# A change to a kernel

A Trainium2 kernel in Tile. Each change is traced through the code before it is run; then its result is given, and at the end why.

## The reference

~~~python
import numpy as np
import jax
import jax.numpy as jnp
def _softmax(x, axis=-1):
    return jax.nn.softmax(x, axis=axis)
def _gelu(x):
    return jax.nn.gelu(x, approximate=True)
def _silu(x):
    return jax.nn.silu(x)
def _sigmoid(x):
    return jax.nn.sigmoid(x)
def _layernorm(x, axis=-1, eps=1e-05):
    m = jnp.mean(x, axis=axis, keepdims=True)
    v = jnp.var(x, axis=axis, keepdims=True)
    return (x - m) / jnp.sqrt(v + eps)
def _scatter_add(tgt, idx, src, axis=0):
    return tgt.at[idx].add(src)
def _segment_sum(src, seg, n):
    return jax.ops.segment_sum(src, seg, n)
kernel_name = 'mk_adaln_ffn_d1_seqx_r2_a35757'
def setup_inputs(seed: int=0):
    np.random.seed(seed)
    _w = jnp.asarray
    def _rec_inputs():
        import jax
        import jax.numpy as jnp
        _rk = jax.random.key(seed)
        x = 0.5 + 0.2887 * jax.random.normal(jax.random.fold_in(_rk, 1), (8, 1024, 512), jnp.float32)
        _lenS = 1024 - jax.random.randint(jax.random.fold_in(_rk, 7), (8,), 0, max(1, 1024 // 4) + 1, jnp.int32)
        _lenS2 = 1024 - jax.random.randint(jax.random.fold_in(_rk, 8), (8,), 0, max(1, 1024 // 4) + 1, jnp.int32)
        condB_zX = jax.random.uniform(jax.random.fold_in(_rk, 11), (8,), jnp.float32, 0.0, 0.983423)
        condB_zY = jax.random.uniform(jax.random.fold_in(_rk, 12), (8,), jnp.float32, 0.0, 0.979075)
        condB_zR = jax.random.uniform(jax.random.fold_in(_rk, 13), (8,), jnp.float32, 0.0, 0.9968)
        return (x, condB_zX, condB_zY, condB_zR)
    x, condB_zX, condB_zY, condB_zR = _rec_inputs()
    def _L0_cond_setup():
        import jax, jax.numpy as jnp
        import numpy as np
        key = jax.random.key(seed)
        k1, k2, k3, k4 = jax.random.split(key, 4)
        B, H, W = (64, 512, 512)
        return {'y': jax.random.uniform(k1, (B, H, W), dtype=jnp.float32), 'zX': jax.random.uniform(k2, (B, 1), dtype=jnp.float32), 'zY': jax.random.uniform(k3, (B, 1), dtype=jnp.float32), 'zR': jax.random.uniform(k4, (B, 1), dtype=jnp.float32), 'dx': 1, 'dy': 1}
    _L0_cond_all = _L0_cond_setup()
    _L0_cond_in = {k: v for k, v in _L0_cond_all.items() if k in ()}
    del _L0_cond_all
    def _L0_ffn_setup():
        import jax, jax.numpy as jnp
        import numpy as np
        LORA_DIM = 16
        LORA_TOKEN_INDEX = 1
        B, S, D, H = (4, 1024, 512, 2048)
        key = jax.random.key(seed)
        ks = jax.random.split(key, 6)
        x = jax.random.normal(ks[0], (B, S, D), dtype=jnp.float32)
        W1 = jax.random.normal(ks[1], (H, D), dtype=jnp.float32) * 0.02
        b1 = jnp.zeros((H,), dtype=jnp.float32)
        W2 = jax.random.normal(ks[2], (D, H), dtype=jnp.float32) * 0.02
        b2 = jnp.zeros((D,), dtype=jnp.float32)
        scale = jnp.asarray(0.001, dtype=jnp.float32)
        return {'x': x, 'W1': W1, 'b1': b1, 'W2': W2, 'b2': b2, 'scale': scale}
    _L0_ffn_all = _L0_ffn_setup()
    _L0_ffn_in = {k: v for k, v in _L0_ffn_all.items() if k in ('W1', 'b1', 'W2', 'b2', 'scale')}
    del _L0_ffn_all
    return {'x': x, 'condB_zX': condB_zX, 'condB_zY': condB_zY, 'condB_zR': condB_zR, 'L0_ffn_W1': _L0_ffn_in['W1'], 'L0_ffn_b1': _L0_ffn_in['b1'], 'L0_ffn_W2': _L0_ffn_in['W2'], 'L0_ffn_b2': _L0_ffn_in['b2'], 'L0_ffn_scale': _L0_ffn_in['scale']}
def reference(x, condB_zX, condB_zY, condB_zR, L0_ffn_W1, L0_ffn_b1, L0_ffn_W2, L0_ffn_b2, L0_ffn_scale):
    import jax
    import jax.numpy as jnp
    def _L0_cond_ref(y, zX, zY, zR, dx, dy):
        import jax, jax.numpy as jnp
        import numpy as np
        yp_x = jnp.pad(y, ((0, 0), (0, 0), (1, 1)), mode='reflect')
        lap_x = (yp_x[:, :, :-2] - 2.0 * y + yp_x[:, :, 2:]) / (dx * dx)
        yp_y = jnp.pad(y, ((0, 0), (1, 1), (0, 0)), mode='reflect')
        lap_y = (yp_y[:, :-2, :] - 2.0 * y + yp_y[:, 2:, :]) / (dy * dy)
        du_dt = zX[:, :, None] * lap_x + zY[:, :, None] * lap_y + zR[:, :, None] * y * (1.0 - y)
        return du_dt
    def _L0_ffn_ref(x, W1, b1, W2, b2, scale):
        import jax, jax.numpy as jnp
        import numpy as np
        LORA_DIM = 16
        LORA_TOKEN_INDEX = 1
        B, S, D, H = (4, 1024, 512, 2048)
        Bx, Sx, Dx = x.shape
        Hx = W1.shape[0]
        lt = jax.lax.dynamic_slice_in_dim(x, LORA_TOKEN_INDEX, LORA_DIM, axis=1)
        even = lt[:, ::2, :]
        odd = lt[:, 1::2, :]
        m1 = (even[:, :4, :, None] * odd[:, :4, None, :]).reshape(Bx, Hx, Dx)
        m2 = (even[:, 4:, :, None] * odd[:, 4:, None, :]).reshape(Bx, Dx, Hx)
        h = jnp.einsum('bsd,hd->bsh', x, W1) + scale * jnp.einsum('bsd,bhd->bsh', x, m1) + b1
        h = jax.nn.gelu(h, approximate=False)
        out = jnp.einsum('bsh,oh->bso', h, W2) + scale * jnp.einsum('bsh,boh->bso', h, m2) + b2
        return out
    x = x + _L0_ffn_ref(_L0_cond_ref(x, condB_zX[:, None], condB_zY[:, None], condB_zR[:, None], 1, 1), L0_ffn_W1, L0_ffn_b1, L0_ffn_W2, L0_ffn_b2, L0_ffn_scale)
    return x
_drawn_inputs = setup_inputs
def setup_inputs(seed=0):
    import zlib
    import numpy as np
    out = dict(_drawn_inputs(seed))
    spreads = {'L0_ffn_b1': (0.0, 0.1), 'L0_ffn_b2': (0.0, 0.1)}
    factors = {'condB_zR': 3.461}
    for name, (base, spread) in spreads.items():
        noise = np.random.default_rng([zlib.crc32(name.encode()), seed]).standard_normal(out[name].shape)
        drawn = base * np.exp(spread * noise) if base else spread * noise
        out[name] = jnp.asarray(drawn.astype(out[name].dtype))
    for name, factor in factors.items():
        out[name] = (out[name] * factor).astype(out[name].dtype)
    return out
~~~

## The kernel

This version passes the check below.

~~~python
from contextlib import ExitStack
import concourse.bass as bass
import concourse.tile as tile
from concourse import mybir
from concourse._compat import with_exitstack
F32 = mybir.dt.float32
F32R = mybir.dt.float32r
AF = mybir.ActivationFunctionType
ALU = mybir.AluOpType
@with_exitstack
def kernel_body(
    ctx: ExitStack,
    tc: tile.TileContext,
    x: bass.AP,
    zx: bass.AP,
    zy: bass.AP,
    zr: bass.AP,
    w1: bass.AP,
    b1: bass.AP,
    w2: bass.AP,
    b2: bass.AP,
    scale: bass.AP,
    out: bass.AP,
):
    nc = tc.nc
    P = 128
    NB, S, D = x.shape
    H = w1.shape[0]
    NQ = H // D
    NT = 8 * NQ
    LA = 2
    const = ctx.enter_context(tc.tile_pool(name="const", bufs=1))
    xin = ctx.enter_context(tc.tile_pool(name="xin", bufs=1))
    tmp = ctx.enter_context(tc.tile_pool(name="tmp", bufs=6))
    stg = ctx.enter_context(tc.tile_pool(name="stg", bufs=5))
    ytp = ctx.enter_context(tc.tile_pool(name="ytp", bufs=2))
    ring = ctx.enter_context(tc.tile_pool(name="ring", bufs=4))
    gp = ctx.enter_context(tc.tile_pool(name="gp", bufs=3))
    ep = ctx.enter_context(tc.tile_pool(name="ep", bufs=2))
    accp = ctx.enter_context(tc.tile_pool(name="accp", bufs=2))
    ps_h = ctx.enter_context(tc.tile_pool(name="ps_h", bufs=4, space=bass.MemoryType.PSUM))
    ps_o = ctx.enter_context(tc.tile_pool(name="ps_o", bufs=1, space=bass.MemoryType.PSUM))
    w1b = const.tile([P, 4, NQ, 4, P], F32, name="w1b")
    w2b = const.tile([P, NQ, 4, D], F32, name="w2b")
    b2bc = const.tile([P, D], F32, name="b2bc")
    b1t = const.tile([P, 32], F32, name="b1t")
    zxs = const.tile([P, NB], F32, name="zxs")
    zys = const.tile([P, NB], F32, name="zys")
    zrs = const.tile([P, NB], F32, name="zrs")
    nzr = const.tile([P, NB], F32, name="nzr")
    k0s = const.tile([P, NB], F32, name="k0s")
    scl = const.tile([P, 1], F32, name="scl")
    xt = x.tensor
    ot = out.tensor
    def bcast(ap, n):
        return bass.AP(ap.tensor, 0, [[0, P], [1, n]])
    xtiles = {}
    def load_x(b, blk):
        X = xin.tile([P, 18, 130], F32, name="X")
        xtiles[b, blk] = X
        for g in range(4):
            c0 = 1 if g == 0 else 0
            c1 = 129 if g == 3 else 130
            col = 128 * g - 1 + c0
            lo, hi = 32 * g, 32 * g + 32
            row = S * b + 512 * blk - 1
            def src(r, npart, nrow, s0=0):
                off = (row + 16 * s0 + r) * D + col
                return bass.AP(xt, off, [[16 * D, npart], [D, nrow], [1, c1 - c0]])
            if b == 0 and blk == 0:
                nc.sync.dma_start(X[lo:hi, 1:18, c0:c1], src(1, 32, 17))
                nc.sync.dma_start(X[lo + 1 : hi, 0:1, c0:c1], src(0, 31, 1, 1))
            elif b == NB - 1 and blk == 1:
                nc.sync.dma_start(X[lo:hi, 0:17, c0:c1], src(0, 32, 17))
                nc.sync.dma_start(X[lo : hi - 1, 17:18, c0:c1], src(17, 31, 1))
            else:
                nc.sync.dma_start(X[lo:hi, :, c0:c1], src(0, 32, 18))
            if blk == 0:
                nc.gpsimd.tensor_copy(X[lo : lo + 1, 0, c0:c1], X[lo : lo + 1, 2, c0:c1])
            else:
                nc.sync.dma_start(
                    X[hi - 1 : hi, 17:18, c0:c1],
                    bass.AP(xt, (S * b + S - 2) * D + col, [[D, 1], [D, 1], [1, c1 - c0]]),
                )
        nc.gpsimd.tensor_copy(X[0:32, :, 0:1], X[0:32, :, 2:3])
        nc.gpsimd.tensor_copy(X[96:128, :, 129:130], X[96:128, :, 127:128])
    acc = {}
    def load_acc(b, blk):
        A = accp.tile([P, 4, D], F32, name="A")
        acc[b, blk] = A
        for jl in range(4):
            nc.sync.dma_start(
                A[32 * jl : 32 * jl + 32, :, :],
                bass.AP(xt, (S * b + 512 * blk + jl) * D, [[16 * D, 32], [4 * D, 4], [1, D]]),
            )
        for n in range(4):
            nc.gpsimd.tensor_tensor(A[:, n, :], A[:, n, :], b2bc, ALU.add)
    def store_acc(b, blk):
        A = acc.pop((b, blk))
        for jl in range(4):
            nc.sync.dma_start(
                bass.AP(ot, (S * b + 512 * blk + jl) * D, [[16 * D, 32], [4 * D, 4], [1, D]]),
                A[32 * jl : 32 * jl + 32, :, :],
            )
    def prep_w(q):
        A = accp.tile([P, 16, P], F32, name="A")
        B = accp.tile([P, 16, P], F32, name="A")
        for g in range(4):
            gs_ = slice(32 * g, 32 * g + 32)
            nc.sync.dma_start(
                A[gs_], bass.AP(w1.tensor, q * D * D + P * g, [[D, 32], [32 * D, 16], [1, P]])
            )
        for g in range(4):
            gs_ = slice(32 * g, 32 * g + 32)
            nc.sync.dma_start(
                B[gs_], bass.AP(w2.tensor, q * D + P * g, [[H, 32], [32 * H, 16], [1, P]])
            )
        for k in range(4):
            nc.vector.transpose(
                w1b[:, :, q, :, 32 * k : 32 * k + 32].rearrange("p d h c -> p h d c"),
                A[:, 4 * k : 4 * k + 4, :].rearrange("p h (d c) -> p h d c", d=4),
            )
        for k in range(4):
            nc.vector.transpose(
                w2b[:, q, :, P * k : P * k + P].rearrange("p f (k s) -> p k f s", k=4),
                B[:, 4 * k : 4 * k + 4, :].rearrange("p k (f c) -> p k f c", f=4),
            )
    stash = {}
    osc = {}
    stage = {}
    def chunk(b, blk, n):
        X = xtiles[b, blk]
        r = 4 * n + 1
        xc = X[:, r : r + 4, 1:129]
        ta = tmp.tile([P, 4, P], F32, name="t")
        tb = tmp.tile([P, 4, P], F32, name="t")
        tcc = tmp.tile([P, 4, P], F32, name="t")
        y = tmp.tile([P, 4, P], F32, name="t")
        nc.scalar.activation(
            tcc, xc, AF.Identity, bias=k0s[:, b : b + 1], scale=nzr[:, b : b + 1]
        )
        nc.vector.tensor_tensor(ta, X[:, r : r + 4, 0:128], X[:, r : r + 4, 2:130], ALU.add)
        nc.vector.tensor_tensor(
            tb, X[:, r - 1 : r + 3, 1:129], X[:, r + 1 : r + 5, 1:129], ALU.add
        )
        nc.vector.tensor_tensor(tcc, tcc, xc, ALU.mult)
        nc.vector.scalar_tensor_tensor(ta, ta, zxs[:, b : b + 1], tcc, ALU.mult, ALU.add)
        nc.vector.scalar_tensor_tensor(y, tb, zys[:, b : b + 1], ta, ALU.mult, ALU.add)
        st = stg.tile([P, 4, P], F32, name="st")
        stage[b, blk, n] = st
        nc.vector.transpose(
            st.rearrange("p f (j s) -> p j f s", j=4), y.rearrange("p j (f c) -> p j f c", f=4)
        )
        if blk == 0:
            if n == 0:
                stash[b] = ep.tile([P, 8, P], F32, name="stash")
                osc[b] = ep.tile([P, 4, 8], F32, name="osc")
            nc.scalar.activation(
                stash[b][:, 2 * n : 2 * n + 2, :], y[:, 1:4:2, :], AF.Copy, scale=scl[:, 0:1]
            )
            o = osc[b]
            if n == 0:
                nc.scalar.copy(o[:, :, 0:1], st[:, :, 64:65])
                nc.scalar.copy(o[:, :, 7:8], st[:, :, 1:2])
            else:
                nc.scalar.copy(o[:, :, 2 * n - 1 : 2 * n + 1], st[:, :, 0:65:64])
    yt = {}
    def split_y(b, blk, n):
        if n == 0:
            yt[b, blk] = (
                ytp.tile([P, 4, 512], F32R, name="yhi"),
                ytp.tile([P, 4, 512], F32R, name="ylo"),
            )
        yh, yl = yt[b, blk]
        st = stage.pop((b, blk, n))
        cs = slice(128 * n, 128 * n + 128)
        nc.scalar.copy(yh[:, :, cs], st)
        nc.vector.tensor_tensor(yl[:, :, cs], st, yh[:, :, cs].bitcast(F32), ALU.subtract)
    evs = {}
    def bcast_e(b, q):
        e1 = ep.tile([P, 4, P], F32, name="e1")
        e2 = ep.tile([P, 4, P], F32, name="e2")
        evs[b, q] = (e1, e2)
        sv = stash[b]
        for g in range(4):
            cs = slice(32 * g, 32 * g + 32)
            nc.gpsimd.partition_broadcast(
                e1[:, :, cs], sv[32 * g : 32 * g + 1, q, :].rearrange("p (f c) -> p f c", f=4)
            )
            nc.gpsimd.partition_broadcast(e2[:, :, cs], sv[32 * g : 32 * g + 1, 4:8, q::4])
    w1e = {}
    w2e = {}
    def split_w(name, eff):
        hi = ring.tile([P, 4, P], F32R, name=name + "h")
        lo = ring.tile([P, 4, P], F32R, name=name + "l")
        nc.scalar.copy(hi, eff)
        nc.vector.tensor_tensor(lo, eff, hi.bitcast(F32), ALU.subtract)
        return hi, lo
    def fold1(b, q, f):
        e1 = evs[b, q][0]
        o = osc[b]
        eff = tmp.tile([P, 4, P], F32, name="t")
        for fd in range(4):
            nc.vector.scalar_tensor_tensor(
                eff[:, fd, :], e1[:, f, :], o[:, fd, q : q + 1], w1b[:, fd, q, f, :],
                ALU.mult, ALU.add,
            )
        w1e[b, q, f] = split_w("w1", eff)
    def fold2(b, q, f):
        e2 = evs[b, q][1]
        o = osc[b]
        eff = tmp.tile([P, 4, P], F32, name="t")
        for t in range(4):
            nc.vector.scalar_tensor_tensor(
                eff[:, t, :], e2[:, t, :], o[:, f, 4 + t : 5 + t], w2b[:, q, f, P * t : P * t + P],
                ALU.mult, ALU.add,
            )
        w2e[b, q, f] = split_w("w2", eff)
    gs = {}
    def where(i):
        b, s = divmod(i, NT)
        return b, s // 8, (s // 4) % 2, s % 4
    def mm1(i):
        b, q, blk, f = where(i)
        wh, wl = w1e[b, q, f]
        yh, yl = yt[b, blk]
        h = ps_h.tile([P, 512], F32, name="h")
        for fd in range(4):
            for k, (w, y) in enumerate(((wh, yh), (wh, yl), (wl, yh))):
                nc.tensor.matmul(
                    h, w[:, fd, :], y[:, fd, :], start=fd == 0 and k == 0, stop=fd == 3 and k == 2
                )
        g = tmp.tile([P, 512], F32, name="t")
        gh = gp.tile([P, 512], F32R, name="gh")
        gl = gp.tile([P, 512], F32R, name="gl")
        nc.scalar.activation(g, h, AF.Gelu, bias=b1t[:, 4 * q + f : 4 * q + f + 1])
        nc.scalar.copy(gh, g)
        nc.vector.tensor_tensor(gl, g, gh.bitcast(F32), ALU.subtract)
        gs[i] = (gh, gl)
    pso = {}
    def mm2(i):
        b, q, blk, f = where(i)
        wh, wl = (w.rearrange("p t o -> p (t o)") for w in w2e[b, q, f])
        gh, gl = gs.pop(i)
        for n in range(4):
            if f == 0:
                pso[n] = ps_o.tile([P, D], F32, name=f"o{n}")
            cs = slice(128 * n, 128 * n + 128)
            for k, (g, w) in enumerate(((gh, wh), (gh, wl), (gl, wh))):
                nc.tensor.matmul(
                    pso[n], g[:, cs], w, start=f == 0 and k == 0, stop=f == 3 and k == 2
                )
        if f == 3:
            A = acc[b, blk]
            for n in range(4):
                nc.vector.tensor_tensor(A[:, n, :], pso[n], A[:, n, :], ALU.add)
            if q == NQ - 1:
                store_acc(b, blk)
    ev = {}
    def at(step, fn, *a):
        ev.setdefault(step, []).append((fn, a))
    first = -40
    for b in range(NB):
        B = NT * b
        if b == 0:
            for n in range(4):
                at(-26 + n, chunk, 0, 0, n)
            for n in range(4):
                at(-10, split_y, 0, 0, n)
            at(-12, bcast_e, 0, 0)
            for f in range(4):
                at(-8 + f, fold1, 0, 0, f)
                at(-8 + f, fold2, 0, 0, f)
        else:
            at(B - 28, load_x, b, 0)
            for n, s in enumerate((22, 21, 14, 13)):
                at(B - s, chunk, b, 0, n)
            for n in range(4):
                at(B - 5, split_y, b, 0, n)
        at(B - 12, load_x, b, 1)
        for n, s in enumerate((6, 5, 4, 3)):
            at(B - s, chunk, b, 1, n)
            at(B - (2, 2, 1, 0)[n], split_y, b, 1, n)
        for q in range(NQ):
            Q = B + 8 * q
            if Q == 0:
                continue
            at(Q - 6, bcast_e, b, q)
            for f in range(4):
                at(Q - 4 + f, fold1, b, q, f)
                at(Q - 2 + f, fold2, b, q, f)
        for blk in range(2):
            at(B + 4 * blk, load_acc, b, blk)
    for q in range(1, NQ):
        at(q - 4, prep_w, q)
    for dst, src in ((zxs, zx), (zys, zy), (zrs, zr)):
        nc.scalar.dma_start(dst, bcast(src, NB))
    nc.scalar.dma_start(scl, bcast(scale, 1))
    load_x(0, 0)
    nc.vector.tensor_scalar(nzr, zrs, -1.0, None, ALU.mult)
    nc.vector.scalar_tensor_tensor(k0s, zxs, -2.0, zrs, ALU.mult, ALU.add)
    nc.vector.scalar_tensor_tensor(k0s, zys, -2.0, k0s, ALU.mult, ALU.add)
    prep_w(0)
    b1r = const.tile([P, 32], F32, name="b1r")
    nc.gpsimd.memset(b1r, 0.0)
    for g in range(4):
        for q in range(NQ):
            lo = 32 * g + 4 * q
            nc.gpsimd.dma_start(
                b1r[lo : lo + 4, :],
                bass.AP(b1.tensor, D * q + P * g, [[32, 4], [1, 32]]),
            )
    nc.vector.transpose(b1t, b1r)
    nc.scalar.dma_start(b2bc, bcast(b2, D))
    N = NB * NT
    for i in range(first, N):
        if 0 <= i + LA < N:
            mm1(i + LA)
        if i >= 0:
            mm2(i)
        for fn, a in ev.get(i, ()):
            fn(*a)
_INS = [
    "x", "condB_zX", "condB_zY", "condB_zR",
    "L0_ffn_W1", "L0_ffn_b1", "L0_ffn_W2", "L0_ffn_b2", "L0_ffn_scale",
]
_OUTS = [((8, 1024, 512), "float32")]
def kernel(**inputs):
    import numpy as _np
    import concourse.bacc as _bacc
    import concourse.tile as _tile
    from concourse import mybir as _mybir
    from concourse.bass_utils import run_bass_kernel_spmd as _run
    nc = _bacc.Bacc("TRN2", target_bir_lowering=False, num_devices=1)
    arrays, args = {}, []
    for name in _INS:
        a = _np.ascontiguousarray(inputs[name])
        if a.ndim == 0:
            a = a.reshape(1)
        arrays[f"in_{name}_dram"] = a
        args.append(nc.dram_tensor(f"in_{name}_dram", a.shape, _mybir.dt.from_np(a.dtype), kind="ExternalInput").ap())
    for i, (shape, dtype) in enumerate(_OUTS):
        dt = _mybir.dt.from_np(_np.dtype(dtype))
        args.append(nc.dram_tensor(f"out_{i}_dram", shape, dt, kind="ExternalOutput").ap())
    with _tile.TileContext(nc) as tc:
        kernel_body(tc, *args)
    r = _run(nc, [arrays], core_ids=[0])
    got = tuple(r.results[0][f"out_{i}_dram"] for i in range(len(_OUTS)))
    return got[0]
~~~

## The check

Each version is built for the chip and then run in the instruction-level simulator with its race detector on. The run must end, and the outputs must be finite and agree with the reference within bounds. A version can fail by a data race, a semaphore race, a deadlock, NaN or inf, wrong values, a read of memory that it has not written, or a refusal by the build. The simulator fills memory that was never written with NaN and refuses most reads of bytes that still belong to an earlier tile. Tile gives a tile its slot at its first write; tiles of one tag take their slots in the order in which the code first writes them, while other ready work may be reordered; a deadlock over slots is found when the kernel is built.

## Change 1, to the kernel above

~~~diff
--- before.py
+++ after.py
@@ -3,6 +3,7 @@
 import concourse.tile as tile
 from concourse import mybir
 from concourse._compat import with_exitstack
+from concourse.masks import make_identity
 F32 = mybir.dt.float32
 F32R = mybir.dt.float32r
 AF = mybir.ActivationFunctionType
@@ -28,22 +29,39 @@
     H = w1.shape[0]
     NQ = H // D
     NT = 8 * NQ
-    LA = 2
+    LA = 3
+    ACTF = {1:1,2:1}
+    F1 = LA + 2
+    F2 = 3
+    FA = 2,3
+    FB = 2,3
+    X1 = (-1,0,1,2)
+    WE = 0
+    W1 = -1
+    W2 = 0
+    R23 = (0, 1)
+    CW = 4
+    EB = 7
+    CH0 = (22, 20, 18, 16)
+    CH1 = (10, 6, 3, 1)
+    SP0 = (5, 5, 5, 5)
+    SP1 = (2, 2, 1, 0)
     const = ctx.enter_context(tc.tile_pool(name="const", bufs=1))
     xin = ctx.enter_context(tc.tile_pool(name="xin", bufs=1))
-    tmp = ctx.enter_context(tc.tile_pool(name="tmp", bufs=6))
+    tmp = ctx.enter_context(tc.tile_pool(name="tmp", bufs=4))
     stg = ctx.enter_context(tc.tile_pool(name="stg", bufs=5))
     ytp = ctx.enter_context(tc.tile_pool(name="ytp", bufs=2))
     ring = ctx.enter_context(tc.tile_pool(name="ring", bufs=4))
-    gp = ctx.enter_context(tc.tile_pool(name="gp", bufs=3))
+    gp = ctx.enter_context(tc.tile_pool(name="gp", bufs=4))
     ep = ctx.enter_context(tc.tile_pool(name="ep", bufs=2))
     accp = ctx.enter_context(tc.tile_pool(name="accp", bufs=2))
     ps_h = ctx.enter_context(tc.tile_pool(name="ps_h", bufs=4, space=bass.MemoryType.PSUM))
     ps_o = ctx.enter_context(tc.tile_pool(name="ps_o", bufs=1, space=bass.MemoryType.PSUM))
-    w1b = const.tile([P, 4, NQ, 4, P], F32, name="w1b")
+    w1b = const.tile([P, NQ, 4, D], F32, name="w1b")
     w2b = const.tile([P, NQ, 4, D], F32, name="w2b")
+    ident = const.tile([P, P], F32, name="ident")
     b2bc = const.tile([P, D], F32, name="b2bc")
-    b1t = const.tile([P, 32], F32, name="b1t")
+    b1t = const.tile([P, NQ, 4], F32, name="b1t")
     zxs = const.tile([P, NB], F32, name="zxs")
     zys = const.tile([P, NB], F32, name="zys")
     zrs = const.tile([P, NB], F32, name="zrs")
@@ -55,35 +73,43 @@
     def bcast(ap, n):
         return bass.AP(ap.tensor, 0, [[0, P], [1, n]])
     xtiles = {}
-    def load_x(b, blk):
-        X = xin.tile([P, 18, 130], F32, name="X")
+    def load_x(b, blk, X=None, cuts=(0, 18), eng=nc.gpsimd):
+        if X is None:
+            X = xin.tile([P, 18, 130], F32, name="X")
         xtiles[b, blk] = X
-        for g in range(4):
-            c0 = 1 if g == 0 else 0
-            c1 = 129 if g == 3 else 130
-            col = 128 * g - 1 + c0
-            lo, hi = 32 * g, 32 * g + 32
-            row = S * b + 512 * blk - 1
-            def src(r, npart, nrow, s0=0):
-                off = (row + 16 * s0 + r) * D + col
-                return bass.AP(xt, off, [[16 * D, npart], [D, nrow], [1, c1 - c0]])
-            if b == 0 and blk == 0:
-                nc.sync.dma_start(X[lo:hi, 1:18, c0:c1], src(1, 32, 17))
-                nc.sync.dma_start(X[lo + 1 : hi, 0:1, c0:c1], src(0, 31, 1, 1))
-            elif b == NB - 1 and blk == 1:
-                nc.sync.dma_start(X[lo:hi, 0:17, c0:c1], src(0, 32, 17))
-                nc.sync.dma_start(X[lo : hi - 1, 17:18, c0:c1], src(17, 31, 1))
-            else:
-                nc.sync.dma_start(X[lo:hi, :, c0:c1], src(0, 32, 18))
-            if blk == 0:
-                nc.gpsimd.tensor_copy(X[lo : lo + 1, 0, c0:c1], X[lo : lo + 1, 2, c0:c1])
-            else:
-                nc.sync.dma_start(
-                    X[hi - 1 : hi, 17:18, c0:c1],
-                    bass.AP(xt, (S * b + S - 2) * D + col, [[D, 1], [D, 1], [1, c1 - c0]]),
-                )
-        nc.gpsimd.tensor_copy(X[0:32, :, 0:1], X[0:32, :, 2:3])
-        nc.gpsimd.tensor_copy(X[96:128, :, 129:130], X[96:128, :, 127:128])
+        row = S * b + 512 * blk - 1
+        cols = [(1, 130), (0, 130), (0, 130), (0, 129)]
+        def dma(g, s0, s1, r0, r1, at=None):
+            c0, c1 = cols[g]
+            if at is None:
+                at = row + 16 * s0 + r0
+            nc.sync.dma_start(
+                X[32 * g + s0 : 32 * g + s1, r0:r1, c0:c1],
+                bass.AP(
+                    xt, at * D + 128 * g - 1 + c0,
+                    [[16 * D, s1 - s0], [D, r1 - r0], [1, c1 - c0]],
+                ),
+            )
+        move = nc.scalar.copy if eng is nc.scalar else eng.tensor_copy
+        for r0, r1 in zip(cuts[:-1], cuts[1:]):
+            first = b == 0 and blk == 0 and r0 == 0
+            final = b == NB - 1 and blk == 1 and r1 == 18
+            for g in range(4):
+                dma(g, 0, 32, r0 + first, r1 - final)
+            rs = slice(max(r0, 1), min(r1, 17))
+            move(X[0:32, rs, 0:1], X[0:32, rs, 2:3])
+            move(X[96:128, rs, 129:130], X[96:128, rs, 127:128])
+            for g in range(4):
+                if first:
+                    dma(g, 1, 32, 0, 1)
+                if final:
+                    dma(g, 0, 31, 17, 18)
+                if blk == 0 and r0 == 0:
+                    lo = 32 * g
+                    c0, c1 = cols[g]
+                    move(X[lo : lo + 1, 0, c0:c1], X[lo : lo + 1, 2, c0:c1])
+                if blk == 1 and r1 == 18:
+                    dma(g, 31, 32, 17, 18, S * b + S - 2)
     acc = {}
     def load_acc(b, blk):
         A = accp.tile([P, 4, D], F32, name="A")
@@ -95,65 +121,88 @@
             )
         for n in range(4):
             nc.gpsimd.tensor_tensor(A[:, n, :], A[:, n, :], b2bc, ALU.add)
-    def store_acc(b, blk):
-        A = acc.pop((b, blk))
+    def store_acc(b, blk, n0=0, n1=4):
+        A = acc[b, blk]
         for jl in range(4):
             nc.sync.dma_start(
-                bass.AP(ot, (S * b + 512 * blk + jl) * D, [[16 * D, 32], [4 * D, 4], [1, D]]),
-                A[32 * jl : 32 * jl + 32, :, :],
-            )
-    def prep_w(q):
-        A = accp.tile([P, 16, P], F32, name="A")
-        B = accp.tile([P, 16, P], F32, name="A")
-        for g in range(4):
-            gs_ = slice(32 * g, 32 * g + 32)
-            nc.sync.dma_start(
-                A[gs_], bass.AP(w1.tensor, q * D * D + P * g, [[D, 32], [32 * D, 16], [1, P]])
-            )
-        for g in range(4):
-            gs_ = slice(32 * g, 32 * g + 32)
-            nc.sync.dma_start(
-                B[gs_], bass.AP(w2.tensor, q * D + P * g, [[H, 32], [32 * H, 16], [1, P]])
-            )
-        for k in range(4):
-            nc.vector.transpose(
-                w1b[:, :, q, :, 32 * k : 32 * k + 32].rearrange("p d h c -> p h d c"),
-                A[:, 4 * k : 4 * k + 4, :].rearrange("p h (d c) -> p h d c", d=4),
-            )
-        for k in range(4):
-            nc.vector.transpose(
-                w2b[:, q, :, P * k : P * k + P].rearrange("p f (k s) -> p k f s", k=4),
-                B[:, 4 * k : 4 * k + 4, :].rearrange("p k (f c) -> p k f c", f=4),
-            )
+                bass.AP(
+                    ot, (S * b + 512 * blk + 4 * n0 + jl) * D,
+                    [[16 * D, 32], [4 * D, n1 - n0], [1, D]],
+                ),
+                A[32 * jl : 32 * jl + 32, n0:n1, :],
+            )
+    w2n = {}
+    def load_w1(q):
+        nc.sync.dma_start(
+            w1b[:, q, :, :], bass.AP(w1.tensor, q * D * D, [[4 * D, P], [D, 4], [1, D]])
+        )
+    def load_w2(q):
+        w2n[q] = min(q + 1, NQ - 1)
+        nc.sync.dma_start(
+            w2b[:, w2n[q], :, :], bass.AP(w2.tensor, q * D, [[H, P], [P * H, 4], [1, D]])
+        )
+    def turn(pt, srcs):
+        for k, a in enumerate(srcs):
+            nc.tensor.transpose(pt[:, P * k : P * k + P], a, ident)
+    def bank(f, early):
+        if early:
+            return ps_o.tile([P, D], F32, name=f"o{f}")
+        return ps_h.tile([P, 512], F32, name="h")
+    turned = {}
+    def prep_w1(q, f, early=False):
+        turn_w1(q, f, early)
+        copy_w1(q, f)
+    def turn_w1(q, f, early=False):
+        pt = turned[q, f] = bank(f, early)
+        turn(pt, [w1b[:, q, f, k::4] for k in range(4)])
+    def copy_w1(q, f):
+        nc.scalar.copy(w1b[:, q, f, :], turned.pop((q, f)))
+    def prep_w2(q, fs, early=False):
+        pts = [bank(f, early) for f in fs]
+        for f, pt in zip(fs, pts):
+            turn(pt, [w2b[:, w2n[q], k, f::4] for k in range(4)])
+        for f, pt in zip(fs, pts):
+            nc.scalar.copy(w2b[:, q, f, :], pt)
     stash = {}
     osc = {}
     stage = {}
+    parts = {}
     def chunk(b, blk, n):
+        react(b, blk, n)
+        stencil(b, blk, n)
+        keep(b, blk, n)
+    def react(b, blk, n):
+        st = stg.tile([P, 4, P], F32, name="st")
+        stage[b, blk, n] = st
+        r = 4 * n + 1
+        nc.scalar.activation(
+            st, xtiles[b, blk][:, r : r + 4, 1:129], AF.Identity,
+            bias=k0s[:, b : b + 1], scale=nzr[:, b : b + 1],
+        )
+    def stencil(b, blk, n, mid=None):
         X = xtiles[b, blk]
         r = 4 * n + 1
-        xc = X[:, r : r + 4, 1:129]
         ta = tmp.tile([P, 4, P], F32, name="t")
-        tb = tmp.tile([P, 4, P], F32, name="t")
-        tcc = tmp.tile([P, 4, P], F32, name="t")
         y = tmp.tile([P, 4, P], F32, name="t")
-        nc.scalar.activation(
-            tcc, xc, AF.Identity, bias=k0s[:, b : b + 1], scale=nzr[:, b : b + 1]
-        )
         nc.vector.tensor_tensor(ta, X[:, r : r + 4, 0:128], X[:, r : r + 4, 2:130], ALU.add)
         nc.vector.tensor_tensor(
-            tb, X[:, r - 1 : r + 3, 1:129], X[:, r + 1 : r + 5, 1:129], ALU.add
+            y, X[:, r - 1 : r + 3, 1:129], X[:, r + 1 : r + 5, 1:129], ALU.add
         )
-        nc.vector.tensor_tensor(tcc, tcc, xc, ALU.mult)
-        nc.vector.scalar_tensor_tensor(ta, ta, zxs[:, b : b + 1], tcc, ALU.mult, ALU.add)
-        nc.vector.scalar_tensor_tensor(y, tb, zys[:, b : b + 1], ta, ALU.mult, ALU.add)
-        st = stg.tile([P, 4, P], F32, name="st")
-        stage[b, blk, n] = st
+        if mid:
+            mid()
+        st = stage[b, blk, n]
+        nc.vector.tensor_tensor(st, st, X[:, r : r + 4, 1:129], ALU.mult)
+        nc.vector.scalar_tensor_tensor(ta, ta, zxs[:, b : b + 1], st, ALU.mult, ALU.add)
+        nc.vector.scalar_tensor_tensor(y, y, zys[:, b : b + 1], ta, ALU.mult, ALU.add)
+        parts[b, blk, n] = y, st
         nc.vector.transpose(
-            st.rearrange("p f (j s) -> p j f s", j=4), y.rearrange("p j (f c) -> p j f c", f=4)
+            st.rearrange("p f (j s) -> p j f s", j=4), y.rearrange("p j (c f) -> p j f c", f=4)
         )
+    def keep(b, blk, n):
+        y, st = parts.pop((b, blk, n))
         if blk == 0:
-            if n == 0:
-                stash[b] = ep.tile([P, 8, P], F32, name="stash")
+            if b not in stash:
+                stash[b] = const.tile([P, 8, P], F32, name="stash")
                 osc[b] = ep.tile([P, 4, 8], F32, name="osc")
             nc.scalar.activation(
                 stash[b][:, 2 * n : 2 * n + 2, :], y[:, 1:4:2, :], AF.Copy, scale=scl[:, 0:1]
@@ -166,7 +215,7 @@
                 nc.scalar.copy(o[:, :, 2 * n - 1 : 2 * n + 1], st[:, :, 0:65:64])
     yt = {}
     def split_y(b, blk, n):
-        if n == 0:
+        if (b, blk) not in yt:
             yt[b, blk] = (
                 ytp.tile([P, 4, 512], F32R, name="yhi"),
                 ytp.tile([P, 4, 512], F32R, name="ylo"),
@@ -176,73 +225,94 @@
         cs = slice(128 * n, 128 * n + 128)
         nc.scalar.copy(yh[:, :, cs], st)
         nc.vector.tensor_tensor(yl[:, :, cs], st, yh[:, :, cs].bitcast(F32), ALU.subtract)
-    evs = {}
-    def bcast_e(b, q):
-        e1 = ep.tile([P, 4, P], F32, name="e1")
-        e2 = ep.tile([P, 4, P], F32, name="e2")
-        evs[b, q] = (e1, e2)
-        sv = stash[b]
+    e1s = {}
+    e2s = {}
+    def bcast_e1(b, q):
+        e1 = e1s[b, q] = ep.tile([P, 4, P], F32, name="e1")
         for g in range(4):
             cs = slice(32 * g, 32 * g + 32)
             nc.gpsimd.partition_broadcast(
-                e1[:, :, cs], sv[32 * g : 32 * g + 1, q, :].rearrange("p (f c) -> p f c", f=4)
-            )
-            nc.gpsimd.partition_broadcast(e2[:, :, cs], sv[32 * g : 32 * g + 1, 4:8, q::4])
+                e1[:, :, cs],
+                stash[b][32 * g : 32 * g + 1, q, :].rearrange("p (c f) -> p f c", f=4),
+            )
+    def bcast_e2(b, q):
+        e2 = e2s[b, q] = ep.tile([P, 4, P], F32, name="e2")
+        for g in range(4):
+            cs = slice(32 * g, 32 * g + 32)
+            nc.gpsimd.partition_broadcast(
+                e2[:, :, cs], stash[b][32 * g : 32 * g + 1, 4:8, q::4]
+            )
     w1e = {}
     w2e = {}
-    def split_w(name, eff):
+    def fold(name, e, o, base, on_act):
         hi = ring.tile([P, 4, P], F32R, name=name + "h")
         lo = ring.tile([P, 4, P], F32R, name=name + "l")
+        eff = tmp.tile([P, 4, P], F32, name="t")
+        base = base.rearrange("p (k h) -> p k h", k=4)
+        for k in range(4):
+            if on_act:
+                nc.scalar.activation(eff[:, k, :], e[k], AF.Copy, scale=o[k])
+            else:
+                nc.vector.scalar_tensor_tensor(
+                    eff[:, k, :], e[k], o[k], base[:, k, :], ALU.mult, ALU.add
+                )
+        if on_act:
+            nc.vector.tensor_tensor(eff, eff, base, ALU.add)
         nc.scalar.copy(hi, eff)
         nc.vector.tensor_tensor(lo, eff, hi.bitcast(F32), ALU.subtract)
         return hi, lo
-    def fold1(b, q, f):
-        e1 = evs[b, q][0]
-        o = osc[b]
-        eff = tmp.tile([P, 4, P], F32, name="t")
-        for fd in range(4):
-            nc.vector.scalar_tensor_tensor(
-                eff[:, fd, :], e1[:, f, :], o[:, fd, q : q + 1], w1b[:, fd, q, f, :],
-                ALU.mult, ALU.add,
-            )
-        w1e[b, q, f] = split_w("w1", eff)
-    def fold2(b, q, f):
-        e2 = evs[b, q][1]
-        o = osc[b]
-        eff = tmp.tile([P, 4, P], F32, name="t")
-        for t in range(4):
-            nc.vector.scalar_tensor_tensor(
-                eff[:, t, :], e2[:, t, :], o[:, f, 4 + t : 5 + t], w2b[:, q, f, P * t : P * t + P],
-                ALU.mult, ALU.add,
-            )
-        w2e[b, q, f] = split_w("w2", eff)
+    def fold1(b, q, f, on_act=False):
+        e = e1s[b, q][:, f, :]
+        o = [osc[b][:, k, q : q + 1] for k in range(4)]
+        w1e[b, q, f] = fold("w1", [e] * 4, o, w1b[:, q, f, :], on_act)
+    def fold2(b, q, f, on_act=False):
+        e = [e2s[b, q][:, k, :] for k in range(4)]
+        o = [osc[b][:, f, 4 + k : 5 + k] for k in range(4)]
+        w2e[b, q, f] = fold("w2", e, o, w2b[:, q, f, :], on_act)
+    plain = [(q, blk) for q in range(NQ) for blk in range(2)]
+    opening = [(0, 0), (1, 0), (1, 1), (0, 1)] + plain[4:]
+    steps = []
+    for b in range(NB):
+        groups = opening if b == 0 else plain
+        for k, (q, blk) in enumerate(groups):
+            steps += [(b, q, blk, f, k) for f in range(4)]
+    N = len(steps)
     gs = {}
-    def where(i):
-        b, s = divmod(i, NT)
-        return b, s // 8, (s // 4) % 2, s % 4
-    def mm1(i):
-        b, q, blk, f = where(i)
+    hs = {}
+    def mm1(i, c0=0, c1=512):
+        b, q, blk, f = steps[i][:4]
         wh, wl = w1e[b, q, f]
         yh, yl = yt[b, blk]
-        h = ps_h.tile([P, 512], F32, name="h")
+        if c0 == 0:
+            hs[i] = ps_h.tile([P, 512], F32, name="h")
+            gs[i] = (
+                gp.tile([P, 512], F32R, name="gh"),
+                gp.tile([P, 512], F32R, name="gl"),
+            )
+        h = hs[i]
+        gh, gl = gs[i]
+        cs = slice(c0, c1)
         for fd in range(4):
             for k, (w, y) in enumerate(((wh, yh), (wh, yl), (wl, yh))):
                 nc.tensor.matmul(
-                    h, w[:, fd, :], y[:, fd, :], start=fd == 0 and k == 0, stop=fd == 3 and k == 2
+                    h[:, cs], w[:, fd, :], y[:, fd, cs],
+                    start=fd == 0 and k == 0, stop=fd == 3 and k == 2,
                 )
-        g = tmp.tile([P, 512], F32, name="t")
-        gh = gp.tile([P, 512], F32R, name="gh")
-        gl = gp.tile([P, 512], F32R, name="gl")
-        nc.scalar.activation(g, h, AF.Gelu, bias=b1t[:, 4 * q + f : 4 * q + f + 1])
-        nc.scalar.copy(gh, g)
-        nc.vector.tensor_tensor(gl, g, gh.bitcast(F32), ALU.subtract)
-        gs[i] = (gh, gl)
+    def act1(i, c0=0, c1=512):
+        b, q, blk, f = steps[i][:4]
+        h = hs[i]
+        gh, gl = gs[i]
+        cs = slice(c0, c1)
+        g = tmp.tile([P, 512], F32, name="t")[:, cs]
+        nc.scalar.activation(g, h[:, cs], AF.Gelu, bias=b1t[:, q, f : f + 1])
+        nc.scalar.copy(gh[:, cs], g)
+        nc.vector.tensor_tensor(gl[:, cs], g, gh[:, cs].bitcast(F32), ALU.subtract)
     pso = {}
-    def mm2(i):
-        b, q, blk, f = where(i)
+    def mm2(i, ns=range(4)):
+        b, q, blk, f, pos = steps[i]
         wh, wl = (w.rearrange("p t o -> p (t o)") for w in w2e[b, q, f])
-        gh, gl = gs.pop(i)
-        for n in range(4):
+        gh, gl = gs[i]
+        for n in ns:
             if f == 0:
                 pso[n] = ps_o.tile([P, D], F32, name=f"o{n}")
             cs = slice(128 * n, 128 * n + 128)
@@ -252,74 +322,136 @@
                 )
         if f == 3:
             A = acc[b, blk]
-            for n in range(4):
+            for n in ns:
                 nc.vector.tensor_tensor(A[:, n, :], pso[n], A[:, n, :], ALU.add)
-            if q == NQ - 1:
+            if pos >= 2 * NQ - 2 and len(ns) == 4:
                 store_acc(b, blk)
     ev = {}
     def at(step, fn, *a):
         ev.setdefault(step, []).append((fn, a))
-    first = -40
     for b in range(NB):
         B = NT * b
-        if b == 0:
-            for n in range(4):
-                at(-26 + n, chunk, 0, 0, n)
-            for n in range(4):
-                at(-10, split_y, 0, 0, n)
-            at(-12, bcast_e, 0, 0)
-            for f in range(4):
-                at(-8 + f, fold1, 0, 0, f)
-                at(-8 + f, fold2, 0, 0, f)
-        else:
+        if b > 0:
             at(B - 28, load_x, b, 0)
-            for n, s in enumerate((22, 21, 14, 13)):
+            for n, s in enumerate(CH0):
                 at(B - s, chunk, b, 0, n)
-            for n in range(4):
-                at(B - 5, split_y, b, 0, n)
-        at(B - 12, load_x, b, 1)
-        for n, s in enumerate((6, 5, 4, 3)):
-            at(B - s, chunk, b, 1, n)
-            at(B - (2, 2, 1, 0)[n], split_y, b, 1, n)
-        for q in range(NQ):
-            Q = B + 8 * q
+            for n, s in enumerate(SP0):
+                at(B - s, split_y, b, 0, n)
+            at(B - 12, load_x, b, 1)
+            for n, s in enumerate(CH1):
+                at(B - s, chunk, b, 1, n)
+            for n, s in enumerate(SP1):
+                at(B - s, split_y, b, 1, n)
+            for blk in range(2):
+                at(B + 4 * blk, load_acc, b, blk)
+        groups = opening if b == 0 else plain
+        starts = [
+            (B + 4 * k, q) for k, (q, blk) in enumerate(groups)
+            if k == 0 or groups[k - 1][0] != q
+        ]
+        for n, (Q, q) in enumerate(starts):
             if Q == 0:
                 continue
-            at(Q - 6, bcast_e, b, q)
+            if n > 1:
+                at(starts[n - 2][0] + 1, bcast_e1, b, q)
+                at(starts[n - 2][0] + 1, bcast_e2, b, q)
+            elif b > 0:
+                at(B - EB, bcast_e1, b, q)
+                at(B - EB, bcast_e2, b, q)
             for f in range(4):
-                at(Q - 4 + f, fold1, b, q, f)
-                at(Q - 2 + f, fold2, b, q, f)
-        for blk in range(2):
-            at(B + 4 * blk, load_acc, b, blk)
-    for q in range(1, NQ):
-        at(q - 4, prep_w, q)
-    for dst, src in ((zxs, zx), (zys, zy), (zrs, zr)):
-        nc.scalar.dma_start(dst, bcast(src, NB))
-    nc.scalar.dma_start(scl, bcast(scale, 1))
-    load_x(0, 0)
+                at(Q - F1 + f, fold1, b, q, f, ACTF[1])
+                at(Q - F2 + f, fold2, b, q, f, ACTF[2])
+    warm = const.tile([P, 1], F32, name="warm")
+    nc.vector.memset(warm, 0.0)
+    nc.scalar.activation(warm, warm, AF.Gelu)
+    nc.scalar.dma_start(zys, bcast(zy, NB))
+    nc.gpsimd.dma_start(zrs, bcast(zr, NB))
+    nc.gpsimd.dma_start(zxs, bcast(zx, NB))
+    load_x(0, 0, cuts=(0, 10, 18), eng=nc.vector)
+    nc.gpsimd.dma_start(scl, bcast(scale, 1))
+    make_identity(nc, ident)
+    load_w1(0)
+    nc.gpsimd.dma_start(b1t, bass.AP(b1.tensor, 0, [[4, P], [D, NQ], [1, 4]]))
+    nc.gpsimd.dma_start(b2bc, bcast(b2, D))
+    load_w2(0)
+    room = w1b[:, 2:4, :, :].rearrange("p q f d -> p (q f d)")[:, 0 : 18 * 130]
+    load_x(0, 1, X=room.rearrange("p (r c) -> p r c", c=130))
+    load_w1(1)
+    load_w2(1)
+    load_acc(0, 0)
     nc.vector.tensor_scalar(nzr, zrs, -1.0, None, ALU.mult)
     nc.vector.scalar_tensor_tensor(k0s, zxs, -2.0, zrs, ALU.mult, ALU.add)
     nc.vector.scalar_tensor_tensor(k0s, zys, -2.0, k0s, ALU.mult, ALU.add)
-    prep_w(0)
-    b1r = const.tile([P, 32], F32, name="b1r")
-    nc.gpsimd.memset(b1r, 0.0)
-    for g in range(4):
-        for q in range(NQ):
-            lo = 32 * g + 4 * q
-            nc.gpsimd.dma_start(
-                b1r[lo : lo + 4, :],
-                bass.AP(b1.tensor, D * q + P * g, [[32, 4], [1, 32]]),
-            )
-    nc.vector.transpose(b1t, b1r)
-    nc.scalar.dma_start(b2bc, bcast(b2, D))
-    N = NB * NT
-    for i in range(first, N):
-        if 0 <= i + LA < N:
-            mm1(i + LA)
-        if i >= 0:
+    for n in (1, 0):
+        react(0, 0, n)
+        stencil(0, 0, n)
+    keep(0, 0, 0)
+    bcast_e1(0, 0)
+    split_y(0, 0, 1)
+    split_y(0, 0, 0)
+    for f in range(4):
+        prep_w1(0, f, early=True)
+        fold1(0, 0, f, f in FA)
+        mm1(f, 0, 256)
+        if f == R23[0]:
+            react(0, 0, 2)
+        if f == R23[1]:
+            react(0, 0, 3)
+    keep(0, 0, 1)
+    for n in (2, 3):
+        stencil(0, 0, n)
+        keep(0, 0, n)
+    for f in range(4):
+        act1(f, 0, 256)
+    split_y(0, 0, 2)
+    split_y(0, 0, 3)
+    bcast_e2(0, 0)
+    prep_w2(0, range(4), early=True)
+    for f in range(4):
+        if f < WE:
+            turn_w1(1, f, early=True)
+    for f in range(4):
+        mm1(f, 256, 512)
+        fold2(0, 0, f, f in FB)
+        act1(f, 256, 512)
+        if f >= CW and f - CW < WE:
+            copy_w1(1, f - CW)
+    for f in range(max(0, min(4 - CW, WE)), WE):
+        copy_w1(1, f)
+    bcast_e1(0, 1)
+    bcast_e2(0, 1)
+    for f in range(4):
+        if f >= WE:
+            at(W1 + f, prep_w1, 1, f)
+        at(W2 + f, prep_w2, 1, (f,))
+    for n in range(4):
+        at(X1[n], chunk, 0, 1, n)
+        at(X1[n], split_y, 0, 1, n)
+    at(6, load_acc, 0, 1)
+    at(8, load_w1, 2)
+    at(8, load_w2, 2)
+    at(9, load_w1, 3)
+    at(11, load_w2, 3)
+    for f in range(4):
+        at(10 + f, prep_w1, 2, f)
+        at(10 + f, prep_w2, 2, (f,))
+        at(16 + f, prep_w1, 3, f)
+    at(18, prep_w2, 3, range(4))
+    done = 4
+    for i in range(-1, N):
+        while done <= min(i + LA, N - 1):
+            mm1(done)
+            act1(done)
+            done += 1
+        if 0 <= i < N - 2:
             mm2(i)
         for fn, a in ev.get(i, ()):
             fn(*a)
+    for n in range(4):
+        for i in (N - 2, N - 1):
+            mm2(i, (n,))
+        if n % 2:
+            store_acc(NB - 1, 1, n - 1, n + 1)
 _INS = [
     "x", "condB_zX", "condB_zY", "condB_zR",
     "L0_ffn_W1", "L0_ffn_b1", "L0_ffn_W2", "L0_ffn_b2", "L0_ffn_scale",
~~~

### Trace

1. Hunks in order.
- Import `make_identity`; `LA` 2→3, new schedule constants; `tmp` 6→4, `gp` 3→4; `w1b` reshaped, `ident` added, `b1t` [P,4,4].
- `load_x`: row cuts, optional `X`, reflect copies limited to rows 1..16.
- `store_acc` by range; `prep_w` replaced by natural loads and PE transposes through tags `h`, `o0..o3`, written back into `w1b` and `w2b`.
- `chunk` split; feature layout `(c f)`; `stash` moved to `const` (one slot).
- `bcast_e1`, `bcast_e2`, `fold` with a ScalarE path.
- `steps`, `mm1`/`act1` by column halves, `mm2` with `ns`.
- New event table, prologue, `room` inside `w1b`, epilogue.

2. Emission order of the main loop. Trip i emits `mm1(i+3)`, `act1(i+3)`, `mm2(i)`, then events of i. `done` starts at 4, so `mm1(4)` comes at i=1. Batch 0 runs groups (0,0) steps 0-3, (1,0) 4-7, (1,1) 8-11, (0,1) 12-15, then (2,0) at 16. Its `starts` are (0,0), (4,1), (12,0), (16,2), (24,3).

3. Is an event registered below the loop's start of -1? `fold1(0,1,f)` sits at 4−5+f = −1..2 and `fold2(0,1,f)` at 1..4. All are at or above −1. `mm1(4+f)` at i=1+f finds `w1e[0,1,f]`, written at −1+f. No missing key.

4. Order inside one step. `at` appends, and the list runs in registration order. The `for b` loop registers `at(Q - F1 + f, fold1, b, q, f, ACTF[1])` first. `at(W1 + f, prep_w1, 1, f)` is registered later, after the prologue, with `W1 = -1`, and `WE = 0` means no early turn of q=1. So step −1 holds `fold1(0,1,0)`, then `prep_w1(1,0)`, then `chunk(0,1,0)`, `split_y(0,1,0)`. Step 0 holds `fold1(0,1,1)`, `prep_w1(1,1)`, and likewise for f=2, 3.

5. What `fold1(0,1,f)` reads. `base` is `w1b[:, 1, f, :]`. In program order its last writer is `load_w1(1)`, whose pattern `[[4 * D, P], [D, 4], [1, D]]` puts W1[512+4p+f, d] at partition p, column d. The fold needs partition = input-feature index and column = hidden index, which `turn_w1` and `copy_w1` produce: block k of `pt` is the transpose of `w1b[:, q, f, k::4]`, giving W1[512+4h+f, 4p+k] at [p, k, h]. Tile derives dependencies from trace order, so `copy_w1(1,f)` waits as a write after the fold's read. The fold adds the untransposed W1[512+4p+f, 128k+h]. The bytes are written and finite. Steps 4-11 of batch 0, both blocks, use a scrambled W1 for hidden units 512..1023. A quarter of the FFN sum for batch 0 is wrong on every schedule. Later batches read the turned copy and are unaffected.

6. Other prep/fold pairs. `prep_w2(1,(f,))` at step f precedes `fold2(0,1,f)` at 1+f. It reads slot 2 and writes slot 1, whose raw q=0 data was consumed by `prep_w2(0, range(4))` in the prologue. `prep_w1(2,f)` at 10+f precedes `fold1(0,2,f)` at 11+f; `prep_w2(2)` at 10+f precedes 13+f. `prep_w1(3,f)` at 16+f precedes 19+f; `prep_w2(3, range(4))` at 18 transposes all four before copying into slot 3, ahead of 21+f. Only q=1 of W1 is inverted.

7. One early load: `at(11, load_w2, 3)` writes `w2b[:, 3]`, since `w2n[3] = min(4,3) = 3`. `load_w2(2)` at step 8 also wrote slot 3 (`w2n[2] = 3`). `prep_w2(2,(f,))` reads slot 3 at steps 10, 11, 12, 13. In step 11 `load_w2(3)` was registered before the `for f` loop, so it is traced before `prep_w2(2,(1,))`. Hence f=1,2,3 of q=2 transpose W2 columns of q=3. `w2b[:, 2, 1:4]` holds the wrong weights for all eight batches: a second certain wrong-value fault, ordered and finite.

8. Can a slot deadlock come first? Tag `h` has 4 banks, `o0..o3` one each, 8 in total. In the prologue `hs[0..3]` fill `h` and are released after `act1(f,256,512)`. Early preps use `o{f}`, released after their copies. Later preps take `h` in trace order; at step 18 four `h` tiles are written before any copy, but all earlier `h` tiles have their `act1` traced already. No cycle there.

9. Ring tags, 4 slots. `w1h`: `fold1(0,1,f)` at −1+f reuses the slot of (0,0,f), last read in the prologue; (0,0,f) is refolded at 7+f into the slot of (0,1,f), whose last reader is `mm1(8+f)` at i=5+f. Steady state: `mm1(Q-4+f)` at Q−7+f precedes the fold at Q−5+f. `w2h`: fold at Q−3+f follows `mm2(Q-4+f)`. `gp`: `gs[i+3]` is allocated with i..i+2 alive, 4 slots; `gs[4]` at i=1 follows `mm2(0)`.

10. `ep` tags, 2 slots. `e1` for (0,0) again at step 5 reuses the slot of the first (0,0). q=2 at step 13 reuses (0,1), folded by step 4. q=3 at 17 reuses the step-5 tiles, whose folds end at 12. For b>0, q=0 is registered at B−7 and its slot's tile (b−1,2) is finished; q=1, also at B−7, needs the slot of (b−1,3), whose `fold2` runs at B−11..B−8. Free. `stash[b]` is first written at B−22, and the last broadcast of b−1 is at (B−32)+9 = B−23 for b>1, and at 17 for b=1.

11. That last case. For b=1, `keep(1,0,0)` at step 10 writes a new `stash` tile in a one-slot tag, while `bcast_e1(0,2)` at 13 and `bcast_e1(0,3)` at 17 still read `stash[0]`. The slot frees only after the step-17 broadcasts. Those need `e1`/`e2` slots freed by folds at 7..12, partly later than step 10 in trace. The write of `stash[1]` is a ScalarE activation that the scheduler may hold while other ready work proceeds. The question is whether its held `y` blocks tag `t`, which is first written in order over 4 slots. `y(1,0,0)` is held from step 10, and `y(1,0,1)` from step 12 (`CH0` gives 10, 12, 14, 16), `y(1,0,2)` from 14, `y(1,0,3)` from 16: all four read by writes into `stash[1]`.

12. Following it. The release needs the step-17 broadcasts, which need `e1`/`e2` slots freed by `fold1(0,0,3)` at 10 and `fold2(0,0,3)` at 12, and the step-13 broadcasts, whose slots were free since step 4. In step 12 the chunk was registered in the b=1 pass, after b=0's folds, so `eff` of `fold2(0,0,3)` is allocated with only one `y` held. Three `t` slots suffice. That fold needs the `w2h` slot freed by `mm2(11)`, traced earlier. The broadcasts are GpSimd work with no `t` tile, so they can be placed early. `e1` of q=3 follows q=2 in tag order without a `t` dependency. The wait resolves without a cycle.

13. Remaining places. `room` is overwritten by `load_w1(2)` at 8 and `load_w1(3)` at 9, after chunks at −1..2. Stencil column 0 and 129 are read only on rows 1..16, which `rs` covers. `mm1(f,256,512)` with `start` clears bits only; the first half was already read by `act1`. `accp`: A(1,0) at 32 follows the store at `pos` 6. SBUF per partition in KiB: const 64+0.5+2+4 plus small, xin 9.2, tmp 8, stg 10, ytp 32, ring 32, gp 16, ep 8.3, accp 16, about 202.5; against the passing version, +4 (gp), +0.5, −4 (tmp), −4 (stash), so smaller.

14. Forecast. No refusal, race or deadlock follows from the printed lines; step 12 is the closest. Two ordered misreads are certain: untransposed W1 in `fold1(0,1,f)` and q=3 data in `prep_w2(2,(1..3))`. The run should end with finite but wrong values.

Verdict before the run: it gives wrong values (chance of passing: 3 in 100).

### Result

The version gave wrong values.

~~~text
output 0 (8, 1024, 512): relative error 2.111e-01 (under 2e-2 is asked for); farthest at (1, 6, 98): 0.6338669061660767 for -0.2588396668434143
~~~

## Trying a fix

Step 7 accounts for batch 1 at (1, 6, 98), 0.6338669061660767 against -0.2588396668434143; step 5's batch-0 fault adds to 2.111e-01. Each `prep_w1(1, f)` must precede its fold, the first before the loop; `load_w2(3)` must fall between steps 13 and 18.

~~~diff
--- before.py
+++ after.py
@@ -37,6 +37,6 @@
     FB = 2,3
     X1 = (-1,0,1,2)
-    WE = 0
-    W1 = -1
+    WE = 1
+    W1 = -2
     W2 = 0
     R23 = (0, 1)
@@ -432,5 +432,5 @@
     at(8, load_w2, 2)
     at(9, load_w1, 3)
-    at(11, load_w2, 3)
+    at(14, load_w2, 3)
     for f in range(4):
         at(10 + f, prep_w1, 2, f)
~~~

Block 0 of the second W1 quarter is turned in the prologue, blocks 1 to 3 at steps -1 to 1, each a step before its fold. The load at 14 follows the last read at 13 and precedes `prep_w2` at 18. The new risk is one more `o0` tile in the prologue; its copy is traced before `mm2(0)` takes that bank. No tile is added to SBUF. A hidden layout slip remains possible, but the index arithmetic agrees. Chance of passing: 91 in 100.

The patched version passed the check.

The run confirms both repairs together; neither hunk ran alone, and the patched version was not run on a chip. It cures both misreads. The try's "the first before the loop" is too strict: inside step −1, `prep_w1(1, 0)` traced ahead of `fold1(0, 1, 0)` would do, for example by registering the preps before `for b in range(NB)`. The patch gives up three steps of lead for `load_w2(3)`.

## Why change 1 failed

Both misreads come from trace order, a rule of the code: `at` appends, events of one step run as registered, and Tile keeps the order of a read and a write of the same bytes as traced. `w2n[q] = min(q + 1, NQ - 1)` gives q=2 and q=3 one staging slot. Before the change, `prep_w` staged raw weights in separate `accp` tiles and was traced before the folds that read its results.

A chip would compute the same wrong values, since the program itself reads the wrong data.

The trace in hindsight. Steps 5 and 7 decided it.

Step 10 misread `starts[n - 2][0] + 1`: "again at step 5", "q=2 at step 13" and "q=3 at 17" are 1, 5 and 13; "at 17 for b=1" is 13, and "the step-5 tiles" are those of step 1.

Step 11 inherits this: "`bcast_e1(0,2)` at 13 and `bcast_e1(0,3)` at 17" are 5 and 13. Only the q=3 broadcasts read `stash[0]` after step 10, so two `keep` calls (steps 10 and 12) are traced before the last read, not four.

Step 12: "step-17 broadcasts" and "step-13 broadcasts" are at 13 and 5. Its conclusion rested on how Tile reorders ready work. The build found no slot deadlock, and the patched version, which leaves `CH0` and the broadcasts as they were, passed.

To carry over. When weights are staged raw and transposed in place through an event table, list per step, in registration order, the load, the transpose and the first consumer of each slot. Check that no later load enters a shared staging slot before its last reader is traced.
